# A change to a kernel

A Trainium2 kernel in Tile for eight cores. Each change is traced through the code before it is run; then its result is given, and at the end why.

## The inputs

From the reference program:

~~~python
kernel_name = 'mk_seq_postln_d1_jaxref_r8_c66989'
~~~

The reference program's inputs, by name, type and shape, before any split over the cores:

~~~text
L0_attn_x: bfloat16 [2, 1024, 128]
L0_attn_qkv_w: bfloat16 [384, 128]
L0_attn_qkv_b: bfloat16 [384]
L0_attn_out_w: bfloat16 [128, 128]
L0_attn_out_b: bfloat16 [128]
L0_ffn_ln1_weight: bfloat16 [128]
L0_ffn_ln1_bias: bfloat16 [128]
L0_ffn_ln2_weight: bfloat16 [128]
L0_ffn_ln2_bias: bfloat16 [128]
L0_ffn_qkv_weight: bfloat16 [256, 128]
L0_ffn_proj_weight: bfloat16 [128, 128]
L0_ffn_router_weight: bfloat16 [128, 8]
L0_ffn_moe_w1: bfloat16 [8, 128, 512]
L0_ffn_moe_w2: bfloat16 [8, 512, 128]
~~~

## The kernel

This version passes the check below.

~~~python
import numpy as np
import ml_dtypes
import concourse.bass as bass
import concourse.tile as tile
from concourse import mybir
from concourse.kernels.custom_comms.mesh import tile_mesh_allgather_device
F32 = mybir.dt.float32
BF16 = mybir.dt.bfloat16
ACTF = mybir.ActivationFunctionType
OP = mybir.AluOpType
AX = mybir.AxisListType
GROUPS = [list(range(8))]
EPS = 1e-5
CAP = 640.0
def input_shard_spec():
    return {}
def _slots(c):
    pair = (c & 4) | ((c & 2) ^ 2)
    quad = (c & 4) ^ 4
    return [c, c ^ 1, pair, pair + 1, quad, quad + 1, quad + 2, quad + 3]
def _tables():
    bf = ml_dtypes.bfloat16
    slopes = 0.5 ** np.arange(16, dtype=np.float64)
    idx = np.arange(128)
    eye = np.eye(128)
    upper = (idx[:, None] < idx[None, :]).astype(np.float64)
    center = eye - 1.0 / 128.0
    head = ((idx[:, None] // 8) == np.arange(16)[None, :]).astype(np.float64)
    first = np.concatenate([eye, head], axis=1).astype(bf)
    sq = np.concatenate([upper, np.ones((128, 128)), center], axis=1).astype(bf)
    dec = np.exp(-slopes[None, :, None] * np.abs(idx[:, None, None] - idx[None, None, :]))
    dec = dec.reshape(128, 2048).astype(bf)
    fq = np.stack([np.exp(-slopes[None, :] * (128 - idx[:, None])), np.exp(-slopes[None, :] * idx[:, None]), np.ones((128, 16))], axis=2)
    stat = fq.reshape(128, 48).astype(np.float32)
    per = np.zeros((8, 128, 224 + 8), np.float32)
    for c in range(8):
        f = np.zeros((128, 7, 16, 2))
        for t, j in enumerate(_slots(c)[1:]):
            if j > c:
                f[:, t, :, 0] = np.exp(-slopes[None, :] * (128 * (j - c - 1) + idx[:, None]))
            else:
                f[:, t, :, 1] = np.exp(-slopes[None, :] * (128 * (c - j) - idx[:, None]))
        per[c, :, :224] = f.reshape(128, 224)
        per[c, :, 224:232] = (np.arange(8) < c).astype(np.float32)
    return first, sq, dec, stat, per
def kernel(tc, ins, outs):
    nc = tc.nc
    out = outs[0]
    ins = {k: v[:] for k, v in ins.items()}
    x = ins["L0_attn_x"]
    first_np, sq_np, dec_np, stat_np, per_np = _tables()
    first_d = nc.inline_tensor(first_np, name="tab_first")
    sq_d = nc.inline_tensor(sq_np, name="tab_sq")
    dec_d = nc.inline_tensor(dec_np, name="tab_dec")
    stat_d = nc.inline_tensor(stat_np, name="tab_stat")
    per_d = nc.inline_tensor(per_np, name="tab_per")
    pid = nc.sync.partition_id()
    PE, ACT, DVE, POOL = (mybir.EngineType.PE, mybir.EngineType.Activation, mybir.EngineType.DVE, mybir.EngineType.Pool)
    with (
        nc.allow_non_contiguous_dma("small vectors"),
        nc.allow_low_precision("bf16 matmul operands"),
        tc.sbuf_pool(name="const", bufs=1) as cp,
        tc.sbuf_pool(name="work", bufs=2) as wp,
        tc.sbuf_pool(name="probs", bufs=4) as pp,
        tc.psum_pool(name="ps_s", bufs=2) as ps_s,
        tc.psum_pool(name="ps_a", bufs=2) as ps_a,
        tc.psum_pool(name="ps_m", bufs=2) as ps_m,
    ):
        def ct(shape, dt, name):
            return cp.tile(shape, dt, name=name)
        def wt(shape, dt, name):
            return wp.tile(shape, dt, name=name, tag=name)
        def mt(shape, dt, name):
            return ps_m.tile(shape, dt, name=name, tag="m")
        first = ct([128, 144], BF16, "first")
        nc.scalar.dma_start(out=first[:], in_=first_d[:])
        ident, head = first[:, 0:128], first[:, 128:144]
        qw_n = ct([128, 3, 128], BF16, "qw_n")
        nc.scalar.dma_start(out=qw_n[:], in_=ins["L0_attn_qkv_w"].rearrange("(a p) d -> p a d", p=128))
        qbr = ct([1, 16, 3, 8], BF16, "qbr")
        nc.scalar.dma_start(out=qbr[:].rearrange("p h e d -> p (h e d)"), in_=ins["L0_attn_qkv_b"].unsqueeze(0))
        sq = ct([128, 384], BF16, "sq")
        nc.scalar.dma_start(out=sq[:], in_=sq_d[:])
        upper, ones, center = (sq[:, i * 128:(i + 1) * 128] for i in range(3))
        c2 = (pid & 4) + 2 - (pid & 2)
        c4 = 4 - (pid & 4)
        c1 = (pid & 6) + 1 - (pid & 1)
        xo_n = [ct([128, 128], BF16, f"xo_n{b}") for b in range(2)]
        nc.sync.dma_start(out=xo_n[0][:], in_=x[0, bass.ds(pid * 128, 128), :])
        xn1 = ct([128, 2, 128], BF16, "xn1")
        nc.sync.dma_start(out=xn1[:], in_=x[:, bass.ds(c1 * 128, 128), :].rearrange("b p d -> p b d"))
        xn2 = [ct([128, 2, 128], BF16, f"xn2{b}") for b in range(2)]
        xn4 = [ct([128, 4, 128], BF16, f"xn4{b}") for b in range(2)]
        per = ct([128, 232], F32, "per")
        dec = ct([128, 2, 1024], BF16, "dec")
        for b in range(2):
            nc.sync.dma_start(out=xn2[b][:], in_=x[b, bass.ds(c2 * 128, 256), :].rearrange("(n p) d -> p n d", p=128))
            if b == 0:
                nc.sync.dma_start(out=per[:], in_=per_d[bass.ds(pid, 1)].rearrange("o p f -> (o p) f"))
                nc.sync.dma_start(out=dec[:].rearrange("p a f -> p (a f)"), in_=dec_d[:])
            nc.sync.dma_start(out=xn4[b][:], in_=x[b, bass.ds(c4 * 128, 512), :].rearrange("(n p) d -> p n d", p=128))
            if b == 0:
                nc.sync.dma_start(out=xo_n[1][:], in_=x[1, bass.ds(pid * 128, 128), :])
        stat = ct([128, 48], F32, "stat")
        nc.sync.dma_start(out=stat[:], in_=stat_d[:])
        rows = ct([4, 128], BF16, "rows")
        for r, nm in enumerate(["L0_ffn_ln1_weight", "L0_ffn_ln1_bias", "L0_ffn_ln2_weight", "L0_ffn_ln2_bias"]):
            nc.sync.dma_start(out=rows[r:r + 1, :], in_=ins[nm].unsqueeze(0))
        orow = ct([1, 128], BF16, "orow")
        nc.sync.dma_start(out=orow[:], in_=ins["L0_attn_out_b"].unsqueeze(0))
        ow_n = ct([128, 128], BF16, "ow_n")
        nc.sync.dma_start(out=ow_n[:], in_=ins["L0_attn_out_w"])
        w2_n = ct([128, 2, 128], BF16, "w2_n")
        nc.sync.dma_start(out=w2_n[:], in_=ins["L0_ffn_qkv_weight"].rearrange("(a p) d -> p a d", p=128))
        pw_n = ct([128, 128], BF16, "pw_n")
        nc.sync.dma_start(out=pw_n[:], in_=ins["L0_ffn_proj_weight"])
        rw_b = ct([128, 8], BF16, "rw_b")
        nc.sync.dma_start(out=rw_b[:], in_=ins["L0_ffn_router_weight"])
        m1 = ct([128, 8, 512], BF16, "m1")
        nc.sync.dma_start(out=m1[:], in_=ins["L0_ffn_moe_w1"].rearrange("e d f -> d e f"))
        m2 = ct([128, 8, 4, 128], BF16, "m2")
        nc.sync.dma_start(out=m2[:], in_=ins["L0_ffn_moe_w2"].rearrange("e (c p) d -> p e c d", p=128))
        fq = stat[:].rearrange("p (h s) -> p h s", s=3)
        ftab = per[:, 0:224].rearrange("p (t h s) -> p t h s", t=7, h=16)
        before = per[:, 224:232]
        xTo = [ct([128, 128], BF16, f"xTo{b}") for b in range(2)]
        xTg = [{1: ct([128, 1, 128], BF16, f"xTa{b}"), 2: ct([128, 2, 128], BF16, f"xTb{b}"), 4: ct([128, 4, 128], BF16, f"xTc{b}")} for b in range(2)]
        kTg = [{0: ct([128, 1, 128], BF16, f"kTo{b}"), 1: ct([128, 1, 128], BF16, f"kTa{b}"), 2: ct([128, 2, 128], BF16, f"kTb{b}"), 4: ct([128, 4, 128], BF16, f"kTc{b}")} for b in range(2)]
        qx = [[ct([128, 8, 128], BF16, f"qx{b}{g}") for g in range(2)] for b in range(2)]
        v0 = [ct([128, 16, 9], BF16, f"v0{b}") for b in range(2)]
        vv = [[ct([128, 16, 2, 9], BF16, f"vv{b}_{t}") for t in range(1, 8)] for b in range(2)]
        wT = ct([128, 3, 16, 8], BF16, "wT")
        wqT, wkT, wvT = (wT[:, i].rearrange("p h d -> p (h d)") for i in range(3))
        hm = ct([128, 16, 128], BF16, "hm")
        mhalf = ct([128, 1], F32, "mhalf")
        one_sq = ct([128, 128], BF16, "one_sq")
        qbp = ct([128, 3, 16, 8], BF16, "qbp")
        btm = ct([128, 128], BF16, "btm")
        fin = [ct([128, 128], BF16, f"fin{b}") for b in range(2)]
        gat = [ct([128, 8, 128], BF16, f"gat{b}") for b in range(2)]
        idf = ct([128, 128], F32, "idf")
        cenf = ct([128, 128], F32, "cenf")
        qs_ = {}
        L = {}
        acc, oo = {}, {}
        SCALE = float(1 / np.sqrt(8.0))
        def xt_of(b, k):
            return xTo[b][:].unsqueeze(1) if k == 0 else xTg[b][k][:]
        def copy(eng, dst, src):
            if eng is nc.scalar:
                nc.scalar.activation(dst, src, ACTF.Identity)
            else:
                eng.tensor_copy(dst, src)
        def load_x(b, k, eng):
            n = max(k, 1)
            src = {0: xo_n[b][:].unsqueeze(1), 1: xn1[:, b:b + 1, :], 2: xn2[b][:], 4: xn4[b][:]}[k]
            p1 = mt([128, n, 128], BF16, "ps_xt")
            for i in range(n):
                nc.tensor.transpose(p1[:, i, :], src[:, i, :], ident)
            copy(eng, xt_of(b, k), p1[:])
        def make_k(b, k, eng):
            n = max(k, 1)
            p2 = mt([128, n, 128], F32, "ps_k")
            nc.tensor.matmul(p2[:].rearrange("p n j -> p (n j)"), wkT, xt_of(b, k).rearrange("p n j -> p (n j)"), start=True, stop=True)
            copy(eng, kTg[b][k][:], p2[:])
        def make_q(b, eng):
            p3 = mt([128, 128], F32, "ps_q")
            nc.tensor.matmul(p3[:], wqT, xTo[b][:], start=True, stop=False)
            nc.tensor.matmul(p3[:], qbp[:, 0].rearrange("p h d -> p (h d)"), one_sq[:], start=False, stop=True)
            qs = qs_[b] = ct([128, 128], BF16, f"qs{b}")
            if eng is nc.scalar:
                nc.scalar.activation(qs[:], p3[:], ACTF.Identity, scale=SCALE)
            else:
                nc.vector.tensor_scalar(qs[:], p3[:], SCALE, None, op0=OP.mult)
        def make_qx(b, g, lo=0, hi=8):
            nc.vector.tensor_tensor(qx[b][g][:, lo:hi], qs_[b][:].unsqueeze(1).broadcast_to([128, hi - lo, 128]), hm[:, 8 * g + lo:8 * g + hi], op=OP.mult)
        def make_v(b, ts, eng):
            p4 = mt([128, len(ts), 16, 8], F32, "ps_v")
            for i, t in enumerate(ts):
                k = 0 if t == 0 else 1 if t == 1 else 2 if t < 4 else 4
                nc.tensor.matmul(p4[:, i].rearrange("p h d -> p (h d)"), xt_of(b, k)[:, t - k, :], wvT, start=True, stop=True)
            for i, t in enumerate(ts):
                if t == 0:
                    nc.vector.tensor_copy(v0[b][:, :, 0:8], p4[:, i])
                else:
                    eng.tensor_tensor(
                        vv[b][t - 1][:, :, :, 0:8],
                        p4[:, i].unsqueeze(2).broadcast_to([128, 16, 2, 8]),
                        ftab[:, t - 1].unsqueeze(3).broadcast_to([128, 16, 2, 8]),
                        op=OP.mult)
        def kblock(b, t):
            k = 0 if t == 0 else 1 if t == 1 else 2 if t < 4 else 4
            return kTg[b][k][:, t - k, :]
        chunks = [(0, t, g) for t in range(8) for g in range(2)] + [(1, t, g) for g in range(2) for t in range(8)]
        prob = {}
        def score(i):
            b, t, g = chunks[i]
            sp = ps_s.tile([128, 2, 512], F32, name="sp", tag="s")
            for j in range(2):
                nc.tensor.matmul(sp[:, j, :], kblock(b, t), qx[b][g][:, 4 * j:4 * j + 4, :].rearrange("p s n -> p (s n)"), start=True, stop=True)
            pr = prob[i] = pp.tile([128, 8, 128], BF16, name="pr", tag="pr")
            nc.scalar.activation(pr[:].rearrange("p h n -> p (h n)"), sp[:].rearrange("p r n -> p (r n)"), ACTF.Exp)
        def decay(i):
            b, t, g = chunks[i]
            pd = wt([128, 8, 128], BF16, "pd")
            nc.vector.tensor_mul(pd[:].rearrange("p h n -> p (h n)"), prob[i][:].rearrange("p h n -> p (h n)"), dec[:, g, :])
            prob[i] = pd
        def apply_v(i):
            b, t, g = chunks[i]
            pr = prob.pop(i)
            fresh = b not in acc
            if fresh:
                acc[b] = ps_a.tile([128, 16, 27], F32, name=f"acc{b}", tag="a")
            for hh in range(8):
                h = 8 * g + hh
                if t == 0:
                    nc.tensor.matmul(acc[b][:, h, 18:27], pr[:, hh, :], v0[b][:, h, :], start=(fresh and hh == 0), stop=False, skip_group_check=True)
                else:
                    nc.tensor.matmul(acc[b][:, h, 0:18], pr[:, hh, :], vv[b][t - 1][:, h].rearrange("p s d -> p (s d)"), start=(fresh and hh == 0), stop=(t == 7), skip_group_check=True)
        def finish_attn(b, h0, n):
            a = acc[b][:, h0:h0 + n]
            if b not in oo:
                oo[b] = ct([128, 16, 8], BF16, f"o{b}")
            t1 = wt([128, n, 3, 9], F32, f"t1_{n}")
            nc.vector.tensor_tensor(t1[:], a.rearrange("p h (s d) -> p h s d", s=3),
                                    fq[:, h0:h0 + n].unsqueeze(3).broadcast_to([128, n, 3, 9]), op=OP.mult)
            t2 = wt([128, n, 9], F32, f"t2_{n}")
            nc.vector.tensor_reduce(t2[:], t1[:].rearrange("p h s d -> p h d s"), axis=AX.X, op=OP.add)
            rc = wt([128, n, 1], F32, f"rc_{n}")
            nc.vector.reciprocal(rc[:], t2[:, :, 8:9])
            nc.vector.tensor_tensor(oo[b][:, h0:h0 + n, :], t2[:, :, 0:8], rc[:].broadcast_to([128, n, 8]), op=OP.mult)
        def late1():
            psr = mt([128, 8], BF16, "ps_rows")
            nc.tensor.transpose(psr[:, 0:4], rows[:], ident[0:4, 0:4])
            cols = ct([128, 4], F32, "cols")
            nc.vector.tensor_copy(cols[:], psr[:, 0:4])
            L["l1w"], L["l1b"], L["l2w"], L["l2b"] = (cols[:, i:i + 1] for i in range(4))
        def late_bv():
            bvp = mt([128, 1], F32, "ps_bv")
            nc.tensor.matmul(bvp[:], qbp[:, 2].rearrange("p h d -> p (h d)"), one_sq[:, 0:1], start=True, stop=True)
            bvb = L["bvb"] = ct([128, 1], BF16, "bvb")
            nc.vector.tensor_copy(bvb[:], bvp[:])
        def late2():
            p = mt([128, 4, 128], BF16, "ps_lw")
            for i, w in enumerate([ow_n[:], pw_n[:], w2_n[:, 0, :], w2_n[:, 1, :]]):
                nc.tensor.transpose(p[:, i, :], w, ident)
            lw = L["lw"] = ct([128, 4, 128], BF16, "lw")
            nc.vector.tensor_copy(lw[:], p[:])
            L["woT"] = lw[:, 0, :]
            wp = L["wpT"] = ct([128, 128], BF16, "wpTh")
            nc.gpsimd.tensor_scalar(wp[:], lw[:, 1, :], 0.5, None, op0=OP.mult)
        def scale_weights():
            w2T = L["w2T"] = L["lw"][:, 2:4, :].rearrange("p a c -> p (a c)")
            w2s = L["w2s"] = ct([128, 256], BF16, "w2s")
            nc.vector.tensor_scalar(w2s[:], w2T, L["l1w"], None, op0=OP.mult)
            bb = L["bb"] = ct([128, 128], BF16, "bb")
            nc.gpsimd.tensor_copy(bb[:], L["l1b"].broadcast_to([128, 128]))
            rwf = L["rwf"] = ct([128, 8], F32, "rwf")
            nc.gpsimd.tensor_copy(rwf[:], rw_b[:])
            rws = L["rws"] = ct([128, 8], F32, "rws")
            nc.vector.tensor_scalar(rws[:], rw_b[:], L["l2w"], None, op0=OP.mult)
            lbb = L["lbb"] = ct([128, 128], F32, "lbb")
            nc.gpsimd.tensor_copy(lbb[:], L["l2b"].broadcast_to([128, 128]))
        def late3():
            bb, w2T, w2s = L["bb"], L["w2T"], L["w2s"]
            pb = mt([128, 256], F32, "ps_b")
            nc.tensor.matmul(pb[:], bb[:], w2T, start=True, stop=True)
            b2 = L["b2"] = ct([128, 8, 4, 8], F32, "b2")
            nc.vector.tensor_copy(b2[:].rearrange("p g e d -> p (g e d)"), pb[:])
            pc = mt([128, 256], F32, "ps_c")
            nc.tensor.matmul(pc[:], center, w2s[:], start=True, stop=True)
            w2c = L["w2c"] = ct([128, 256], BF16, "w2c")
            nc.vector.tensor_copy(w2c[:], pc[:])
        def late4():
            pt = mt([1, 128], F32, "ps_t")
            nc.tensor.matmul(pt[:], L["bvb"][:], L["woT"], start=True, stop=True)
            nc.vector.tensor_tensor(btm[0:1, :], pt[:], orow[:], op=OP.add)
            rwf, rws, lbb = L["rwf"], L["rws"], L["lbb"]
            pr = mt([128, 2, 8], F32, "ps_rw")
            nc.tensor.matmul(pr[:, 0, :], cenf[:], rws[:], start=True, stop=True)
            nc.tensor.matmul(pr[:, 1, :], lbb[:], rwf[:], start=True, stop=True)
            rwc = ct([128, 2, 8], F32, "rwc")
            nc.vector.tensor_copy(rwc[:], pr[:])
            L["rwc"], L["lb"] = rwc[:, 0, :], rwc[:, 1, :]
        def var_of(src, name):
            st = wt([128, 6], F32, "st")
            nc.vector.bn_stats(st[:], src)
            mv = wt([128, 2], F32, "mv" + name)
            return st, mv
        def rsqrt(mv, name, a, c):
            ve = wt([128, 1], F32, "ve" + name)
            nc.vector.tensor_scalar(ve[:], mv[:, 1:2], a, c, op0=OP.mult, op1=OP.add)
            rs = wt([128, 1], F32, "rs" + name)
            nc.gpsimd.tensor_tensor(rs[:], ve[:], mhalf[:], op=OP.pow)
            return rs
        S_ = {0: {}, 1: {}}
        def pre_y(b):
            pyy = mt([128, 2, 128], F32, "ps_y")
            xo = xTo[b][:]
            nc.tensor.matmul(pyy[:, 0, :], xo, ident, start=True, stop=False, skip_group_check=True)
            nc.tensor.matmul(pyy[:, 0, :], one_sq[:], btm[:], start=False, stop=False, skip_group_check=True)
            nc.tensor.matmul(pyy[:, 1, :], ident, xo, start=False, stop=False, skip_group_check=True)
            nc.tensor.matmul(pyy[:, 1, :], btm[:], one_sq[:], start=False, stop=False, skip_group_check=True)
            S_[b]["py"] = pyy
        def post_attn(b):
            S = S_[b]
            late_act = nc.scalar if b == 1 else nc.vector
            p = mt([128, 128], BF16, "ps_oT")
            nc.tensor.transpose(p[:], oo[b][:].rearrange("p h d -> p (h d)"), ident)
            oT = wt([128, 128], BF16, "oT")
            nc.vector.tensor_copy(oT[:], p[:])
            yield
            pyy = S["py"]
            nc.tensor.matmul(pyy[:, 0, :], oT[:], L["woT"], start=False, stop=False, skip_group_check=True)
            nc.tensor.matmul(pyy[:, 1, :], L["woT"], oT[:], start=False, stop=True, skip_group_check=True)
            py, pyT = pyy[:, 0, :], pyy[:, 1, :]
            st, mv = var_of(py, "a")
            yT = wt([128, 128], BF16, "yT")
            nc.vector.tensor_copy(yT[:], pyT)
            nc.vector.bn_aggr(mv[:], st[:])
            rs1 = rsqrt(mv, "n", 1.0 + EPS, EPS * EPS)
            rs0 = rsqrt(mv, "a", 1.0, EPS)
            yield
            pq = mt([128, 256], F32, "ps_q2")
            nc.tensor.matmul(pq[:], yT[:], L["w2c"][:], start=True, stop=True)
            yield
            q2 = ct([128, 8, 4, 8], F32, f"q2_{b}")
            bias = L["b2"] if b == 0 else S_[0]["b2"]
            nc.vector.scalar_tensor_tensor(q2[:].rearrange("p g e d -> p (g e d)"), pq[:], rs1[:], bias[:].rearrange("p g e d -> p (g e d)"), op0=OP.mult, op1=OP.add)
            o2 = wt([128, 8, 2, 8], BF16, "o2")
            x1 = S["x1"] = ct([128, 128], F32, f"x1_{b}")
            if b == 0:
                nc.vector.tensor_scalar(o2[:], q2[:, :, 3:4, :].broadcast_to([128, 8, 2, 8]), 2.0, None, op0=OP.mult)
                nc.vector.tensor_scalar(x1[:], py, mv[:, 0:1], rs0[:], op0=OP.subtract, op1=OP.mult)
                v02 = S["v02"] = ct([128, 8, 1, 8], F32, "v02")
                nc.gpsimd.tensor_scalar(v02[:], q2[:, :, 3:4, :], 2.0, None, op0=OP.mult)
                b21 = S["b2"] = ct([128, 8, 4, 8], F32, "b21")
                nc.gpsimd.tensor_copy(b21[:, :, 0:2, :], L["b2"][:, :, 0:2, :])
                nc.gpsimd.tensor_tensor(b21[:, :, 2:4, :], L["b2"][:, :, 2:4, :], q2[:, :, 2:4, :], op=OP.subtract)
            else:
                pr2 = wt([128, 8, 2, 8], F32, "pr2")
                nc.vector.tensor_tensor(pr2[:], q2[:, :, 0:2, :], q2[:, :, 2:3, :].broadcast_to([128, 8, 2, 8]), op=OP.mult)
                vm = wt([128, 8, 1, 8], F32, "vm")
                nc.gpsimd.tensor_tensor(vm[:], q2[:, :, 3:4, :], S_[0]["v02"][:], op=OP.add)
                d = wt([128, 8, 2], F32, "d")
                nc.vector.tensor_reduce(d[:], pr2[:], axis=AX.X, op=OP.add)
                th = wt([128, 8, 2], F32, "th")
                nc.scalar.activation(th[:], d[:], ACTF.Tanh, scale=float(0.5 / np.sqrt(8.0)))
                nc.vector.tensor_scalar(x1[:], py, mv[:, 0:1], rs0[:], op0=OP.subtract, op1=OP.mult)
                yield
                tm = wt([128, 8, 2, 8], F32, "tm")
                nc.vector.tensor_tensor(tm[:], q2[:, :, 3:4, :].broadcast_to([128, 8, 2, 8]), th[:].unsqueeze(3).broadcast_to([128, 8, 2, 8]), op=OP.mult)
                nc.vector.tensor_tensor(o2[:], tm[:], vm[:].broadcast_to([128, 8, 2, 8]), op=OP.add)
            yield
            ph = mt([128, 2, 128], F32, "ps_h")
            nc.tensor.matmul(ph[:, 0, :], idf[:], x1[:], start=True, stop=False, skip_group_check=True)
            if b == 0:
                yield
            nc.tensor.matmul(ph[:, 1, :], x1[:], idf[:], start=False, stop=False, skip_group_check=True)
            p = mt([128, 128], BF16, "ps_o2T")
            nc.tensor.transpose(p[:], o2[:].rearrange("p g j d -> p (g j d)"), ident)
            o2T = wt([128, 128], BF16, "o2T")
            nc.vector.tensor_copy(o2T[:], p[:])
            yield
            nc.tensor.matmul(ph[:, 0, :], o2T[:], L["wpT"][:], start=False, stop=False, skip_group_check=True)
            nc.tensor.matmul(ph[:, 1, :], L["wpT"][:], o2T[:], start=False, stop=True, skip_group_check=True)
            hh, hhT = ph[:, 0, :], ph[:, 1, :]
            st, mv = var_of(hh, "b")
            nc.vector.bn_aggr(mv[:], st[:])
            rs = rsqrt(mv, "b", 1.0, EPS)
            hT = wt([128, 128], F32, "hT")
            copy(late_act, hT[:], hhT)
            yield
            base = S["base"] = ct([128, 128], F32, f"base_{b}")
            z = wt([128, 128], BF16, "z")
            pl = mt([128, 8], F32, "ps_l")
            nc.tensor.matmul(pl[:], hT[:], L["rwc"], start=True, stop=True)
            nc.vector.tensor_scalar(z[:], hh, mv[:, 0:1], rs[:], op0=OP.subtract, op1=OP.mult)
            if b == 0:
                nc.vector.tensor_add(base[:], hh, x1[:])
            yield
            p = mt([128, 128], BF16, "ps_zT") if b == 0 else ps_s.tile([128, 128], BF16, name="ps_zT1", tag="s")
            nc.tensor.transpose(p[:], z[:], ident)
            lg = ct([128, 8], F32, f"lg{b}")
            nc.vector.scalar_tensor_tensor(lg[:], pl[:], rs[:], L["lb"], op0=OP.mult, op1=OP.add)
            mx = wt([128, 8], F32, "mx")
            nc.vector.max(mx[:], lg[:])
            x2 = S["x2"] = ct([128, 128], BF16, f"x2_{b}")
            if b == 1:
                nc.scalar.activation(x2[:], p[:], ACTF.Identity, scale=L["l2w"], bias=L["l2b"])
            selb = wt([128, 8], BF16, "selb")
            nc.vector.tensor_scalar(selb[:], lg[:], mx[:, 1:2], None, op0=OP.is_ge)
            if b == 0:
                nc.vector.tensor_scalar(x2[:], p[:], L["l2w"], L["l2b"], op0=OP.mult, op1=OP.add)
            yield
            pc = mt([128, 2, 8], F32, "ps_cnt")
            nc.tensor.matmul(pc[:, 1, :], ones, selb[:], start=True, stop=True)
            nc.tensor.matmul(pc[:, 0, :], upper, selb[:], start=True, stop=True)
            cnt = ct([128, 8], BF16, f"cnt_{b}")
            nc.vector.tensor_copy(cnt[:], pc[:, 1, :])
            pos = ct([128, 8], F32, f"pos_{b}")
            nc.vector.tensor_copy(pos[:], pc[:, 0, :])
            ng = ct([128, 1], F32, f"ng{b}")
            nc.vector.tensor_scalar(ng[:], mx[:, 0:1], mx[:, 1:2], -0.5, op0=OP.add, op1=OP.mult)
            if b == 1:
                nc.vector.tensor_add(base[:], hh, x1[:])
            tw = ct([128, 8], F32, f"tw{b}")
            S["lg"], S["ng"] = lg, ng
            every = ct([128, 8, 8], BF16, f"every_{b}")
            tile_mesh_allgather_device(tc, every[:], cnt[:], "R p f -> S p R f", replica_groups=GROUPS)
            S["pos"], S["every"], S["tw"], S["selb"] = pos, every, tw, selb
            yield
        def gate_tanh(b):
            nc.scalar.activation(S_[b]["tw"][:], S_[b]["lg"][:], ACTF.Tanh, bias=S_[b]["ng"][:])
        def gates(b):
            S = S_[b]
            w = S["w"] = ct([128, 8], F32, f"w_{b}")
            nc.vector.tensor_scalar(w[:], S["tw"][:], 0.5, 0.5, op0=OP.mult, op1=OP.add)
            nc.vector.tensor_mul(w[:], w[:], S["selb"][:])
        def weights(b):
            S = S_[b]
            tmp = wt([128, 8, 8], F32, "rtmp")
            nc.vector.tensor_tensor(tmp[:], S["every"][:].rearrange("p r e -> p e r"), before.unsqueeze(1).broadcast_to([128, 8, 8]), op=OP.mult)
            r0 = wt([128, 8], F32, "r0")
            nc.vector.tensor_reduce(r0[:], tmp[:], axis=AX.X, op=OP.add)
            if b == 0:
                r1 = wt([128, 8], F32, "r1")
                nc.vector.tensor_reduce(r1[:], S["every"][:].rearrange("p r e -> p e r"), axis=AX.X, op=OP.add)
                lim = S["lim"] = ct([128, 8], F32, "lim")
                nc.vector.tensor_scalar(lim[:], r1[:], -1.0, CAP - 0.5, op0=OP.mult, op1=OP.add)
            else:
                lim = S_[0]["lim"]
            S["r0"], S["lim"] = r0, lim
        def weights2(b):
            S = S_[b]
            r0, lim = S["r0"], S["lim"]
            pf = wt([128, 8], F32, "pf")
            nc.vector.tensor_add(pf[:], S["pos"][:], r0[:])
            kp = wt([128, 8], F32, "kp")
            if b == 0:
                nc.vector.tensor_scalar(kp[:], pf[:], CAP, None, op0=OP.is_lt)
            else:
                nc.vector.tensor_tensor(kp[:], pf[:], lim[:], op=OP.is_lt)
            wk = S["wk"] = ct([128, 8], F32, f"wk_{b}")
            nc.vector.tensor_mul(wk[:], kp[:], S["w"][:])
        hid, up = {}, {}
        def gemm1(b, e2):
            g = ps_s.tile([128, 2, 4, 128], F32, name="g", tag="s")
            for j in range(2):
                for c in range(4):
                    nc.tensor.matmul(g[:, j, c, :], m1[:, 2 * e2 + j, 128 * c:128 * c + 128], S_[b]["x2"][:], start=True, stop=True)
            ac = hid[b, e2] = pp.tile([128, 2, 4, 128], BF16, name="ac", tag="ac")
            nc.scalar.activation(ac[:].rearrange("p j c n -> p (j c n)"), g[:].rearrange("p j c n -> p (j c n)"), ACTF.Gelu)
        def gemm2(b, e2):
            if (b, e2) == (1, 3):
                up[b, e2] = mt([128, 2, 128], F32, "ps_e1")[:]
            elif (b, e2) == (1, 2):
                up[b, e2] = ps_a.tile([128, 2, 128], F32, name="ps_e", tag="a")[:]
            elif e2 % 2 == 0:
                p = ps_a.tile([128, 4, 128], F32, name="ps_e", tag="a")
                up[b, e2], up[b, e2 + 1] = p[:, 0:2, :], p[:, 2:4, :]
            p = up[b, e2]
            for j in range(2):
                for c in range(4):
                    nc.tensor.matmul(p[:, j, :], hid[b, e2][:, j, c, :], m2[:, 2 * e2 + j, c, :], start=(c == 0), stop=(c == 3))
        def combine(b, e):
            S = S_[b]
            if e == 0:
                S["am"] = ct([128, 128], F32, f"am_{b}")
            prev = S["base"] if e == 0 else S["am"]
            nc.vector.scalar_tensor_tensor(S["am"][:], up[b, e // 2][:, e % 2, :], S["wk"][:, e:e + 1], prev[:], op0=OP.mult, op1=OP.add)
        def final_stats(b):
            am = S_[b]["am"]
            st, mv = var_of(am[:], "c")
            nc.vector.bn_aggr(mv[:], st[:])
            S_[b]["mv"], S_[b]["rs"] = mv, rsqrt(mv, "c", 1.0, EPS)
        def final_out(b):
            S = S_[b]
            nc.vector.tensor_scalar(fin[b][:], S["am"][:], S["mv"][:, 0:1], S["rs"][:], op0=OP.subtract, op1=OP.mult)
            tile_mesh_allgather_device(tc, gat[b][:], fin[b][:], "R (a n) d -> S (R a) n d", {"n": 8}, replica_groups=GROUPS)
            nc.sync.dma_start(out=out[b].rearrange("(p n) d -> p n d", n=8), in_=gat[b][:])
        def keep_warm(n):
            w = ps_s.tile([128, 512], F32, name="wps", tag="s")
            for _ in range(n):
                nc.tensor.matmul(w[:], warm[:, 0:128], warm[:], start=True, stop=True)
        with tc.manual_schedule(engines={PE, ACT, DVE, POOL}):
            warm = ct([128, 512], BF16, "warm")
            nc.vector.memset(warm[:], 0.0)
            nc.vector.memset(qbp[:], 0.0)
            nc.vector.memset(btm[:], 0.0)
            nc.gpsimd.memset(one_sq[:], 1.0)
            nc.gpsimd.memset(mhalf[:], -0.5)
            keep_warm(7)
            nc.vector.tensor_copy(hm[:, 0:8], head[:, 0:8].unsqueeze(2).broadcast_to([128, 8, 128]))
            nc.vector.tensor_copy(qbp[0:1], qbr[:].rearrange("p h e d -> p e h d"))
            nc.gpsimd.tensor_copy(hm[:, 8:16], head[:, 8:16].unsqueeze(2).broadcast_to([128, 8, 128]))
            ps = mt([128, 3, 128], BF16, "ps_qw")
            for a in range(3):
                nc.tensor.transpose(ps[:, a, :], qw_n[:, a, :], ident)
            nc.vector.tensor_copy(wT[:], ps[:].rearrange("p a c -> p (a c)").rearrange("p (h e d) -> p e h d", e=3, d=8))
            for b in range(2):
                nc.gpsimd.memset(v0[b][:, :, 8:9], 1.0)
            for b in range(2):
                for t in range(1, 8):
                    nc.gpsimd.tensor_copy(vv[b][t - 1][:, :, :, 8:9], ftab[:, t - 1].unsqueeze(3))
            nc.gpsimd.tensor_copy(idf[:], ident)
            nc.gpsimd.tensor_copy(cenf[:], center)
            load_x(0, 0, nc.scalar)
            make_q(0, nc.scalar)
            make_k(0, 0, nc.scalar)
            make_qx(0, 0, 0, 4)
            make_qx(0, 0, 4, 8)
            load_x(0, 1, nc.scalar)
            score(0)
            make_qx(0, 1)
            make_k(0, 1, nc.vector)
            chain0 = post_attn(0)
            stages = {
                0: lambda: (make_v(0, [0], nc.vector), load_x(0, 2, nc.vector)),
                1: lambda: (make_k(0, 2, nc.vector), make_v(0, [1], nc.vector), decay(0)),
                2: lambda: (load_x(0, 4, nc.vector), decay(1)),
                3: lambda: make_v(0, [2, 3], nc.vector),
                4: lambda: make_k(0, 4, nc.vector),
                5: lambda: make_v(0, [4, 5], nc.vector),
                6: lambda: make_v(0, [6, 7], nc.vector),
                7: lambda: load_x(1, 0, nc.vector),
                8: lambda: (make_k(1, 0, nc.vector), make_q(1, nc.vector)),
                9: lambda: (load_x(1, 1, nc.vector), load_x(1, 2, nc.vector), make_qx(1, 0)),
                10: lambda: (make_v(1, [0], nc.vector), make_k(1, 1, nc.vector)),
                11: lambda: (make_k(1, 2, nc.vector), late1(), make_qx(1, 1)),
                12: lambda: (load_x(1, 4, nc.vector), make_v(1, [1], nc.vector)),
                13: lambda: (make_v(1, [2, 3], nc.vector), late_bv()),
                14: lambda: make_k(1, 4, nc.vector),
                15: lambda: (late2(), make_v(1, [4, 5], nc.vector)),
                16: lambda: (make_v(1, [6, 7], nc.vector), scale_weights()),
                17: lambda: (decay(16), finish_attn(0, 0, 16)),
                18: lambda: late3(),
                19: lambda: late4(),
                20: lambda: (next(chain0), pre_y(0)),
                21: lambda: next(chain0),
                22: lambda: next(chain0),
                23: lambda: next(chain0),
                24: lambda: next(chain0),
                25: lambda: (decay(24), next(chain0)),
                26: lambda: next(chain0),
                28: lambda: next(chain0),
                29: lambda: (finish_attn(1, 0, 8), next(chain0)),
                30: lambda: (next(chain0), pre_y(1)),
            }
            ready = {}
            for i in range(32):
                ready.setdefault(i + (4 if i < 2 else 2 if chunks[i][1] == 0 else 1), []).append(i)
            for i in range(32):
                if i + 1 < 32:
                    score(i + 1)
                for j in ready.get(i, []):
                    apply_v(j)
                if i in stages:
                    stages[i]()
            apply_v(31)
            finish_attn(1, 8, 8)
            gemm1(0, 0)
            gate_tanh(0)
            gemm1(0, 1)
            chain1 = post_attn(1)
            next(chain1)
            gates(0)
            next(chain1)
            gemm1(0, 2)
            gemm2(0, 0)
            weights(0)
            next(chain1)
            gemm1(0, 3)
            gemm2(0, 1)
            next(chain1)
            next(chain1)
            gemm2(0, 2)
            gemm2(0, 3)
            next(chain1)
            weights2(0)
            next(chain1)
            keep_warm(3)
            combine(0, 0)
            combine(0, 1)
            next(chain1)
            keep_warm(1)
            next(chain1)
            combine(0, 2)
            next(chain1)
            gemm1(1, 0)
            gemm1(1, 1)
            gate_tanh(1)
            gemm1(1, 2)
            gemm1(1, 3)
            for e2 in range(4):
                gemm2(1, e2)
            for e in range(3, 8):
                combine(0, e)
            gates(1)
            weights(1)
            weights2(1)
            final_stats(0)
            combine(1, 0)
            combine(1, 1)
            final_out(0)
            for e in range(2, 8):
                combine(1, e)
            final_stats(1)
            final_out(1)
~~~

## The check

Each version is built for the chip and then run in the instruction-level simulator with its race detector on. The run must end, and the outputs must be finite and agree with the reference within bounds. A version can fail by a data race, a semaphore race, a deadlock, NaN or inf, wrong values, a read of memory that it has not written, or a refusal by the build. The simulator fills memory that was never written with NaN and refuses most reads of bytes that still belong to an earlier tile. Tile gives a tile its slot at its first write; tiles of one tag take their slots in the order in which the code first writes them, while other ready work may be reordered; a deadlock over slots is found when the kernel is built.

## Change 1, to the kernel above

~~~diff
--- before.py
+++ after.py
@@ -179,6 +179,10 @@
             for i, t in enumerate(ts):
                 k = 0 if t == 0 else 1 if t == 1 else 2 if t < 4 else 4
                 nc.tensor.matmul(p4[:, i].rearrange("p h d -> p (h d)"), xt_of(b, k)[:, t - k, :], wvT, start=True, stop=True)
+            if eng is nc.gpsimd:
+                vf = wt([128, 2, 16, 8], F32, "vf")
+                nc.vector.tensor_copy(vf[:, 0:len(ts)], p4[:])
+                p4 = vf
             for i, t in enumerate(ts):
                 if t == 0:
                     nc.vector.tensor_copy(v0[b][:, :, 0:8], p4[:, i])
@@ -221,11 +225,16 @@
             a = acc[b][:, h0:h0 + n]
             if b not in oo:
                 oo[b] = ct([128, 16, 8], BF16, f"o{b}")
-            t1 = wt([128, n, 3, 9], F32, f"t1_{n}")
-            nc.vector.tensor_tensor(t1[:], a.rearrange("p h (s d) -> p h s d", s=3),
-                                    fq[:, h0:h0 + n].unsqueeze(3).broadcast_to([128, n, 3, 9]), op=OP.mult)
+            k = 2 if n == 16 else 3
+            t1 = wt([128, n, k, 9], F32, f"t1_{n}")
+            nc.vector.tensor_tensor(t1[:], a[:, :, 0:9 * k].rearrange("p h (s d) -> p h s d", s=k),
+                                    fq[:, h0:h0 + n, 0:k].unsqueeze(3).broadcast_to([128, n, k, 9]), op=OP.mult)
             t2 = wt([128, n, 9], F32, f"t2_{n}")
-            nc.vector.tensor_reduce(t2[:], t1[:].rearrange("p h s d -> p h d s"), axis=AX.X, op=OP.add)
+            if n == 16:
+                nc.vector.tensor_add(t2[:], t1[:, :, 0, :], a[:, :, 18:27])
+                nc.vector.tensor_add(t2[:], t2[:], t1[:, :, 1, :])
+            else:
+                nc.vector.tensor_reduce(t2[:], t1[:].rearrange("p h s d -> p h d s"), axis=AX.X, op=OP.add)
             rc = wt([128, n, 1], F32, f"rc_{n}")
             nc.vector.reciprocal(rc[:], t2[:, :, 8:9])
             nc.vector.tensor_tensor(oo[b][:, h0:h0 + n, :], t2[:, :, 0:8], rc[:].broadcast_to([128, n, 8]), op=OP.mult)
@@ -392,6 +401,9 @@
             nc.vector.tensor_scalar(selb[:], lg[:], mx[:, 1:2], None, op0=OP.is_ge)
             if b == 0:
                 nc.vector.tensor_scalar(x2[:], p[:], L["l2w"], L["l2b"], op0=OP.mult, op1=OP.add)
+            ng = ct([128, 1], F32, f"ng{b}")
+            nc.vector.tensor_scalar(ng[:], mx[:, 0:1], mx[:, 1:2], -0.5, op0=OP.add, op1=OP.mult)
+            S["lg"], S["ng"] = lg, ng
             yield
             pc = mt([128, 2, 8], F32, "ps_cnt")
             nc.tensor.matmul(pc[:, 1, :], ones, selb[:], start=True, stop=True)
@@ -400,18 +412,15 @@
             nc.vector.tensor_copy(cnt[:], pc[:, 1, :])
             pos = ct([128, 8], F32, f"pos_{b}")
             nc.vector.tensor_copy(pos[:], pc[:, 0, :])
-            ng = ct([128, 1], F32, f"ng{b}")
-            nc.vector.tensor_scalar(ng[:], mx[:, 0:1], mx[:, 1:2], -0.5, op0=OP.add, op1=OP.mult)
             if b == 1:
                 nc.vector.tensor_add(base[:], hh, x1[:])
-            tw = ct([128, 8], F32, f"tw{b}")
-            S["lg"], S["ng"] = lg, ng
             every = ct([128, 8, 8], BF16, f"every_{b}")
             tile_mesh_allgather_device(tc, every[:], cnt[:], "R p f -> S p R f", replica_groups=GROUPS)
-            S["pos"], S["every"], S["tw"], S["selb"] = pos, every, tw, selb
+            S["pos"], S["every"], S["selb"] = pos, every, selb
             yield
         def gate_tanh(b):
-            nc.scalar.activation(S_[b]["tw"][:], S_[b]["lg"][:], ACTF.Tanh, bias=S_[b]["ng"][:])
+            tw = S_[b]["tw"] = ct([128, 8], F32, f"tw{b}")
+            nc.scalar.activation(tw[:], S_[b]["lg"][:], ACTF.Tanh, bias=S_[b]["ng"][:])
         def gates(b):
             S = S_[b]
             w = S["w"] = ct([128, 8], F32, f"w_{b}")
@@ -466,9 +475,16 @@
         def combine(b, e):
             S = S_[b]
             if e == 0:
-                S["am"] = ct([128, 128], F32, f"am_{b}")
-            prev = S["base"] if e == 0 else S["am"]
-            nc.vector.scalar_tensor_tensor(S["am"][:], up[b, e // 2][:, e % 2, :], S["wk"][:, e:e + 1], prev[:], op0=OP.mult, op1=OP.add)
+                S["am"], S["an"] = ct([128, 128], F32, f"am_{b}"), ct([128, 128], F32, f"an_{b}")
+            src, w = up[b, e // 2][:, e % 2, :], S["wk"][:, e:e + 1]
+            if e == 1:
+                nc.vector.tensor_scalar(S["an"][:], src, w, None, op0=OP.mult)
+                return
+            dst = S["an"] if e in (3, 5) else S["am"]
+            prev = S["base"] if e == 0 else dst
+            nc.vector.scalar_tensor_tensor(dst[:], src, w, prev[:], op0=OP.mult, op1=OP.add)
+            if e == 5:
+                nc.vector.tensor_add(S["am"][:], S["am"][:], S["an"][:])
         def final_stats(b):
             am = S_[b]["am"]
             st, mv = var_of(am[:], "c")
@@ -490,7 +506,7 @@
             nc.vector.memset(btm[:], 0.0)
             nc.gpsimd.memset(one_sq[:], 1.0)
             nc.gpsimd.memset(mhalf[:], -0.5)
-            keep_warm(7)
+            keep_warm(6)
             nc.vector.tensor_copy(hm[:, 0:8], head[:, 0:8].unsqueeze(2).broadcast_to([128, 8, 128]))
             nc.vector.tensor_copy(qbp[0:1], qbr[:].rearrange("p h e d -> p e h d"))
             nc.gpsimd.tensor_copy(hm[:, 8:16], head[:, 8:16].unsqueeze(2).broadcast_to([128, 8, 128]))
@@ -515,6 +531,7 @@
             make_qx(0, 1)
             make_k(0, 1, nc.vector)
             chain0 = post_attn(0)
+            V1 = nc.gpsimd
             stages = {
                 0: lambda: (make_v(0, [0], nc.vector), load_x(0, 2, nc.vector)),
                 1: lambda: (make_k(0, 2, nc.vector), make_v(0, [1], nc.vector), decay(0)),
@@ -523,33 +540,33 @@
                 4: lambda: make_k(0, 4, nc.vector),
                 5: lambda: make_v(0, [4, 5], nc.vector),
                 6: lambda: make_v(0, [6, 7], nc.vector),
-                7: lambda: load_x(1, 0, nc.vector),
+                7: lambda: (load_x(1, 0, nc.vector), late1()),
                 8: lambda: (make_k(1, 0, nc.vector), make_q(1, nc.vector)),
                 9: lambda: (load_x(1, 1, nc.vector), load_x(1, 2, nc.vector), make_qx(1, 0)),
                 10: lambda: (make_v(1, [0], nc.vector), make_k(1, 1, nc.vector)),
-                11: lambda: (make_k(1, 2, nc.vector), late1(), make_qx(1, 1)),
-                12: lambda: (load_x(1, 4, nc.vector), make_v(1, [1], nc.vector)),
-                13: lambda: (make_v(1, [2, 3], nc.vector), late_bv()),
+                11: lambda: (make_k(1, 2, nc.vector), late_bv(), make_qx(1, 1)),
+                12: lambda: (late2(), load_x(1, 4, nc.vector)),
+                13: lambda: (make_v(1, [1], V1), scale_weights()),
                 14: lambda: make_k(1, 4, nc.vector),
-                15: lambda: (late2(), make_v(1, [4, 5], nc.vector)),
-                16: lambda: (make_v(1, [6, 7], nc.vector), scale_weights()),
-                17: lambda: (decay(16), finish_attn(0, 0, 16)),
-                18: lambda: late3(),
-                19: lambda: late4(),
-                20: lambda: (next(chain0), pre_y(0)),
+                15: lambda: late3(),
+                16: lambda: (late4(), make_v(1, [2, 3], V1)),
+                17: lambda: (finish_attn(0, 0, 16), decay(16)),
+                18: lambda: make_v(1, [4, 5], V1),
+                19: lambda: (next(chain0), pre_y(0)),
+                20: lambda: (next(chain0), make_v(1, [6, 7], V1)),
                 21: lambda: next(chain0),
                 22: lambda: next(chain0),
                 23: lambda: next(chain0),
                 24: lambda: next(chain0),
-                25: lambda: (decay(24), next(chain0)),
-                26: lambda: next(chain0),
-                28: lambda: next(chain0),
-                29: lambda: (finish_attn(1, 0, 8), next(chain0)),
-                30: lambda: (next(chain0), pre_y(1)),
+                25: lambda: (next(chain0), decay(24)),
+                27: lambda: next(chain0),
+                28: lambda: (next(chain0), finish_attn(1, 0, 8)),
+                29: lambda: next(chain0),
+                30: lambda: pre_y(1),
             }
             ready = {}
             for i in range(32):
-                ready.setdefault(i + (4 if i < 2 else 2 if chunks[i][1] == 0 else 1), []).append(i)
+                ready.setdefault(i + (4 if chunks[i][1] == 0 else 1), []).append(i)
             for i in range(32):
                 if i + 1 < 32:
                     score(i + 1)
@@ -564,34 +581,31 @@
             gemm1(0, 1)
             chain1 = post_attn(1)
             next(chain1)
+            gemm1(0, 2)
             gates(0)
             next(chain1)
-            gemm1(0, 2)
+            weights(0)
+            next(chain1)
+            gemm1(0, 3)
             gemm2(0, 0)
-            weights(0)
-            next(chain1)
-            gemm1(0, 3)
+            next(chain1)
+            next(chain1)
             gemm2(0, 1)
-            next(chain1)
-            next(chain1)
             gemm2(0, 2)
+            next(chain1)
+            weights2(0)
+            next(chain1)
             gemm2(0, 3)
-            next(chain1)
-            weights2(0)
-            next(chain1)
-            keep_warm(3)
             combine(0, 0)
             combine(0, 1)
             next(chain1)
             keep_warm(1)
             next(chain1)
+            gate_tanh(1)
             combine(0, 2)
             next(chain1)
-            gemm1(1, 0)
-            gemm1(1, 1)
-            gate_tanh(1)
-            gemm1(1, 2)
-            gemm1(1, 3)
+            for e2 in range(4):
+                gemm1(1, e2)
             for e2 in range(4):
                 gemm2(1, e2)
             for e in range(3, 8):
@@ -599,11 +613,11 @@
             gates(1)
             weights(1)
             weights2(1)
+            for e in range(6):
+                combine(1, e)
             final_stats(0)
-            combine(1, 0)
-            combine(1, 1)
-            final_out(0)
-            for e in range(2, 8):
+            for e in range(6, 8):
                 combine(1, e)
             final_stats(1)
+            final_out(0)
             final_out(1)
~~~

### Trace

1. Hunks in order.
- `make_v`: for `eng is nc.gpsimd`, a work tile `vf` [128,2,16,8] F32 (1 KiB, two slots) takes a DVE copy of PSUM `p4`, and `p4` is rebound to it.
- `finish_attn`: for n == 16, two factors plus two adds replace the three-factor reduce.
- `post_attn`: `ng` and `S["lg"], S["ng"]` move above the S8 yield; `tw` moves into `gate_tanh`.
- `combine`: second accumulator `an`.
- `keep_warm(6)`.
- Stage table reshuffled, `V1 = nc.gpsimd`.
- `ready`: every t == 0 chunk now waits 4, which moves chunk 16 to step 20 and chunk 24 to step 28.
- Tail: the gemm1, gemm2, chain1, combine and final_out order; `keep_warm(3)` gone.

2. Does Pool touch PSUM in `make_v`? The Trainium skill's PSUM page says GpSimd has no PSUM access. `nc.vector.tensor_copy(vf[:, 0:len(ts)], p4[:])` evacuates on DVE, and `p4 = vf` precedes the multiply, so Pool reads `vf[:, i]` and `ftab`, both SBUF. The operands are [128,16,2,8], three free dims, as on DVE before. For ts = [1] only `vf[:,0:1]` is written and only i = 0 is read. No call mixes t = 0 with Pool: stage 10 passes `nc.vector`. Column 8 of `vv` was written in the setup loop.

3. `vf` slots: uses at stages 13, 16, 18, 20. The third waits on Pool's stage 13 product. Pool ahead of that holds only setup work. The fourth waits on stage 16's products, behind `scale_weights` copies that need `cols` (stage 7) and `rw_b` (DMA). No cycle arises.

4. Are the V tiles ready before use? Batch 1, g = 0: chunk 17 (t=1) applied at 18, `vv[1][0]` from 13. Chunk 18 (t=2) at 19, from 16. Chunk 20 (t=4) at 21, from 18. Chunk 22 (t=6) at 23, from 20. Chunk 16 (t=0) at 20, `v0[1]` from 10. Inputs: `load_x(1,1)` and `(1,2)` at 9, `(1,4)` at 12. Each producer is earlier in program order, and Tile supplies the semaphores.

5. Which matmul now opens `acc[1]`? Step 18 holds only chunk 17, so fresh is true at t = 1 and `start=(fresh and hh == 0)` sits in that branch too. It clears the bits of the bank; the tile is 16*27*4 = 1728 bytes, one bank. At step 20 chunk 16 writes 18:27 with start=False on clear bits and overwrites. `ready[28]` is [24, 27], after which stage 28 runs `finish_attn(1, 0, 8)`; g = 0 chunks finished by 24. For batch 0, chunks 0 and 1 still go at 4 and 5. Accumulation is complete in both.

6. `pr` slots (4) and `pd` slots (2). Chunk 20's exp, issued at step 19, needs a free slot; chunk 16's is freed by `decay(16)` at 17. Chunk 28's exp at step 27 needs a free slot; chunk 24's is freed by `decay(24)` at 25. `pd` holds 16 from 17 to 20 and 24 from 25 to 28, never more than two. `finish_attn(0,0,16)` ahead of `decay(16)` waits for chunk 15's apply at step 16, which waits on neither.

7. `finish_attn` for n = 16: factors `fq[..., 0:2]` on columns 0:18, then `a[:, :, 18:27]` added raw. `_tables` stacks `np.ones((128, 16))` as the third factor, so the sum is equal. The add has one PSUM input, which the PSUM page permits. n = 8 gives k = 3, the old expression.

8. Constants moved earlier. `late1` at 7 gives l1w to l2b; `late_bv` at 11; `late2` at 12; `scale_weights` at 13 uses `L["lw"]` and `cols`; `late3` at 15 uses bb and w2s; `late4` at 16 uses bvb, woT, rws, lbb and writes `btm`. `pre_y(0)` at 19 reads `btm`; S3 at 21 reads `w2c`. All defined in time.

9. Chain counts. Batch 0 has ten yields (S4 once, S5 twice); nexts at 19, 20, 21, 22, 23, 24, 25, 27, 28, 29 make ten. Batch 1 also has ten (S4 twice, S5 once); the tail has ten `next(chain1)`.

10. Tag "m" with two slots is the deadlock candidate. Stage 19: ps_oT and pyy. Stage 20: pyy and p4, with p4 freed by the `vf` copy behind S2's DVE work, whose PE matmuls are earlier. Stage 21: pyy and pq; stage 22 reads and frees both. 23–24: ph and o2T. 25: ph. 27: ph and pl, ph freed by `base`. 28: pl and zT. 29: pc. 30: pyy(1). Tail: pyy+oT, pyy+pq, ph+o2T, ph+pl, ph+pc (pl freed by `lg`), then ps_e1. Never three live.

11. Tags "s", "ac", "a" in the tail. g(0,2) waits on gelu(0,0), g(0,3) on gelu(0,1); neither gelu waits on later PE work. `ac` of gemm1(1,0) waits for gemm2(0,0), which is ahead on PE. In "a": acc0 was freed at 17 and serves E00; acc1 was freed by `finish_attn(1,8,8)` and serves E02; gemm2(1,0) waits for `combine(0, 3)`; gemm2(1,2) waits for combine(0,7). Those combines precede any DVE work needing gemm2(1,*). `zT1` follows the readerless `wps`, and its reader `x2` does not wait on gemm1(1,0).

12. `gate_tanh(1)` now runs before S9. It reads lg and `S["ng"]`, both set in S8, and creates its own `tw`. `gates(1)` reads `selb` after S9 sets it. `gate_tanh(0)` runs after chain0 has ended.

13. `combine`: e = 0 am = base + u0; e = 1 writes an; e = 2 and 4 into am; 3 and 5 into an; after 5 am += an; 6 and 7 into am. Eight terms, with `an` written at e = 1 before e = 3 reads it. `final_stats(0)` follows combine(0,7), `final_stats(1)` follows combine(1,7). `mvc` and `rsc` have two slots for two batches, so `final_out(0)` reading late is safe.

14. The two final gathers are now adjacent. They use separate `fin[b]` and `gat[b]`, in the same order on every core. The body of `tile_mesh_allgather_device` is left out, so its inner semaphores cannot be judged here.

15. Weighing: no fault found. The riskiest new access is Pool's read of `vf`, closed by the DVE copy plus `p4 = vf`; next comes the "m" tag around stages 19–22, closed by S4 releasing pyy and pq. The forecast is a pass, with residual doubt over the unseen gather.

Verdict before the run: it passes the check (chance of passing: 87 in 100).

### Result

The version passed the check.

## Why change 1 passed

A near version deadlocked:

~~~text
concourse.bass_interp.DeadlockException: Deadlock detected!
Tile ps_v_734 (needed by I-735, InstMatmult from kernel.py::181) is waiting for a slot of tag 'm' of pool 'ps_m' (bufs=2); all of that tag's slots are held by ps_q2_732, ps_y_677.
If the tiles on a line above must be live at the same time, raise bufs= for their tag or give some of them another tag.
Core 0, ins I-736, InstMatmult from kernel.py::181 deadlocked waiting for instruction I-735, InstMatmult from kernel.py::181 to start in instruction I-736
Core 0, ins I-738, InstTensorCopy from kernel.py::184 deadlocked waiting for instruction I-735, InstMatmult from kernel.py::181 to complete in instruction I-738
[cut]
~~~

From that version to this one:

~~~diff
--- before.py
+++ after.py
@@ -554,6 +554,6 @@
                 18: lambda: make_v(1, [4, 5], V1),
                 19: lambda: (next(chain0), pre_y(0)),
-                20: lambda: next(chain0),
-                21: lambda: (next(chain0), make_v(1, [6, 7], V1)),
+                20: lambda: (next(chain0), make_v(1, [6, 7], V1)),
+                21: lambda: next(chain0),
                 22: lambda: next(chain0),
                 23: lambda: next(chain0),
~~~

Tag "m" of `ps_m` has two slots, and stages 19 to 22 leave little room. `pre_y(0)` makes `ps_y` at stage 19; S4 at stage 22 still reads it, through the `x1` line on `py`. `ps_q2`, written in S3, is first read by S4's `q2` line. Between S3 and S4 both slots are therefore held.

This version runs `20: lambda: (next(chain0), make_v(1, [6, 7], V1))`, which is S2 and then `make_v`. The other slot was freed by the `oT` copy, so `ps_v` takes it, and `nc.vector.tensor_copy(vf[:, 0:len(ts)], p4[:])` releases it with no need of S4. S3 at stage 21 then puts `ps_q2` there.

The near version ran `make_v` after S3. Its message says `ps_v_734` waits while `ps_q2_732, ps_y_677` hold the slots. The matmuls wait on S4's DVE reads; those stand behind the `vf` copy in DVE order, and the copy (likely I-738, "waiting for instruction I-735") waits on the matmuls.

The deciding rule is that when a third tile of a two-slot tag is needed, the readers that free at least one of the first two must not wait on, or be queued behind, work that needs the third. It comes from the message and the code's order under `tc.manual_schedule`. The build found the cycle, so no program existed for a chip.

The trace in hindsight. Step 10 decided it: stage 20 holds "pyy and p4, with p4 freed by the `vf` copy", before `pq` appears at stage 21.

Step 3 is false: "Pool ahead of that holds only setup work." `late2()` at stage 12 also issues `nc.gpsimd.tensor_scalar(wp[:], lw[:, 1, :], 0.5, ...)` on Pool before stage 13's product. It needs only the `lw` copy of the same stage, so the conclusion there stands.

Recounts agree elsewhere: ten yields and ten `next` calls per batch, and chunks 16 and 24 applied at steps 20 and 28.

Step 14 rested on the left-out gather body; the pass settles that doubt for the simulator only.

To carry over. When a stage table is reshuffled under a manual schedule, count the live tiles of each small PSUM tag at every new allocation, and check that the reads freeing a slot are not queued behind work that needs that allocation.
